# A change to a kernel

A Trainium2 kernel in raw Bass. Each change is traced through the code before it is run; then its result is given, and at the end why.

## The inputs

The reference program's inputs, by name, type and shape:

~~~text
x: float32 [32, 128, 256]
ctx_1024: float32 [32, 128, 256]
L0_xattn_igate_w: float32 [8, 768]
L0_xattn_igate_b: float32 [8]
L0_xattn_fgate_w: float32 [8, 768]
L0_xattn_fgate_b: float32 [8]
L0_xattn_out_w: float32 [256]
L0_ffn_gate_w: float32 [256, 8]
L0_ffn_w1: float32 [8, 256, 1024]
L0_ffn_b1: float32 [8, 1024]
L0_ffn_w2: float32 [8, 1024, 256]
L0_ffn_b2: float32 [8, 256]
~~~

## The kernel

This version passes the check below. Parts that the changes do not touch are left out, as marked.

~~~python
from contextlib import ExitStack
import concourse.bass as bass
from concourse import mybir
ALU = mybir.AluOpType
ACT = mybir.ActivationFunctionType
AX = mybir.AxisListType.X
F32 = mybir.dt.float32
F16 = mybir.dt.float16
BF16 = mybir.dt.bfloat16
I32 = mybir.dt.int32
P = 128
R = 2 * P
# ... lines 13 to 17 left out
class Chain:
    def __init__(self, sem, per_step):
        self.sem, self.per_step, self.base, self.n = sem, per_step, 0, 0
    def begin(self, step, n=0):
        self.base, self.n = step * self.per_step, n
    def inc(self, ins):
        self.n += 1
        ins.then_inc(self.sem, 1)
    def wait(self, eng):
        eng.wait_ge(self.sem, self.base + self.n)
    def link(self, eng, ins):
        self.inc(ins)
        self.wait(eng)
    def end(self, n=None):
        assert self.n == (self.per_step if n is None else n), (self.n, self.per_step)
def build(nc, x, ctx_in, igate_w, igate_b, fgate_w, fgate_b, out_w, gate_w, w1, b1, w2, b2, out):
    NB, S, D = x.shape
    NH = igate_b.shape[0]
    DH = D // NH
    HG = P // DH
    KC = D // P
    NE, _, F = w1.shape
    FC = F // P
    SB = 4
    NSTEP = NB // SB
    T = NB * S
    G = SB * NH
    QK_SCALE = float(DH) ** -0.5
    assert S == P and D == KC * P and NH == KC * HG and NSTEP % 2 == 0
# ... lines 47 to 58 left out
    LATE_BIG = NBIG - EARLY
    assert NT == NBIG + NE - 1 and R == 2 * P and NE % 2 == 0
# ... lines 61 to 67 stand in the diff
    ctx_dram = ctx_in.rearrange("(g j) s d -> g s j d", j=SB)
    out_dram = out.rearrange("(g j) s d -> g s j d", j=SB)
# ... lines 70 to 76 left out
    with ExitStack() as ctx:
        def sb(name, shape, dt=F32):
            return ctx.enter_context(nc.sbuf_tensor(name, shape, dt))
        def sem(name):
            return ctx.enter_context(nc.semaphore(name))
# ... lines 82 to 88 left out
        vaug = sb("v_centred_and_one", [P, 2, SB, NH, DH + 1])
        qkT = sb("q_and_k_halves", [P, 2, SB, 2, 2 * KC, P], F16)
        E = sb("decay_slots", [P, SB, NH, P])
        Hs = sb("h_slots", [P, SB, NH, DH + 1])
        work = sb("work", [P, SB, D])
        stage = sb("weight_stage", [P, 2, PW])
        ident = sb("ident", [P, P])
# ... lines 96 to 98 left out
        low = sb("low", [3 * G, 1])
        ident_h = sb("ident_bf16", [P, P], BF16)
        minus_h = sb("minus_ident_f16", [P, P], F16)
        never = sb("minus_big_above", [P, P], BF16)
# ... lines 103 to 109 stand in the diff
        wraw = E[0:2 * NH, 0, :, :].rearrange("p a c -> p (a c)")[:, 0:3 * D]
        wgr = E[:, 2, 0, 0:6 * KC * NH].rearrange("p (c o) -> p c o", c=3 * KC)
        graw = E[:, 3, 0, 0:2 * NH].rearrange("p (a h) -> p a h", a=2)
        b1raw = E[0:NE * FC, 1, 0, :]
        gwr = E[:, 3, 1, 0:KC * NE].rearrange("p (k e) -> p k e", k=KC)
        wg = sb("gate_w_halves", [P, 2, 2 * KC, 2 * NH], F16)
# ... lines 116 to 152 left out
        nb2 = sb("minus_mean_rstd_x1", [P, SB])
        gs = sb("gates", [P, SB, 2, NH])
# ... lines 155 to 163 stand in the diff
        hv = sb("h_var", [P, G])
        hln = ssq
        ht = sb("h_newton", [P, G])
        hy = sb("h_rstd", [P, G])
# ... lines 168 to 185 left out
        zeros = v_old[:, SB * NH * (DH + 1) - ROW:]
# ... lines 187 to 190 left out
        ps_s = ctx.enter_context(nc.psum_tensor("scores", [P, HG, 512], F32))
        ps_h = ctx.enter_context(nc.psum_tensor("pv", [P, 512], F32))
        ps_m = ctx.enter_context(nc.psum_tensor("gate_bank", [P, 512], F32))
        ps_x = ctx.enter_context(nc.psum_tensor("route_bank", [P, 512], F32))
# ... lines 195 to 202 stand in the diff
        s_held = sem("held")
        s_const = sem("const_in")
# ... lines 205 to 216 left out
        s_pick = [sem(f"pick{n}_steps") for n in range(2)]
# ... lines 218 to 225 left out
        c_dn = Chain(sem("dve_next"), DVE_NEXT)
        c_dh = Chain(sem("dve_here"), DVE_HERE)
        c_an = Chain(sem("act_next"), ACT_NEXT)
        c_ah = Chain(sem("act_here"), ACT_HERE)
        c_dl = Chain(sem("dve_last"), DVE_LAST)
        c_cho = Chain(sem("dve_choose"), DVE_CHOOSE)
        c_rec = Chain(sem("dve_records"), DVE_RECORDS)
        c_al = Chain(sem("act_last"), ACT_LAST)
        c_a2 = Chain(sem("act_second"), 1)
        c_ax = Chain(sem("act_log_f"), 1)
        c_dg = Chain(sem("dve_gates"), DVE_GATES)
# ... lines 237 to 254 left out
        s_cs = sem("log_f_summed")
# ... lines 256 to 266 stand in the diff
        s_cm = sem("c_ready")
# ... lines 268 to 289 left out
        def number(step):
            return step[0] * 2 + step[1]
        def some(step, n):
            return not (isinstance(step[0], int) and number(step) < n)
# ... lines 294 to 297 left out
        S0, S1, S2, S3 = (divmod(g, 2) for g in range(4))
# ... lines 299 to 346 left out
        with nc.Block() as block:
            @block.sync
            def _(sp):
# ... lines 350 to 354 left out
                def weights(step, n):
                    g, half, q = number(step), n % 2, n // 2
                    if n >= 2 or some(step, 1):
                        sp.wait_ge(s_lo, g * 4 + (n - 1))
                        sp.sem_inc(s_held, 1)
# ... lines 360 to 363 left out
                def load_x(step):
                    g = number(step)
                    if some(step, 1):
                        sp.wait_ge(s_tq, g * SB)
                        sp.sem_inc(s_held, 1)
                    sp.dma_start(xin[:, :, :], xs_dram[g]).then_inc(s_x, 16)
                def load_ctx(step):
                    g = number(step)
                    if some(step, 1):
                        sp.wait_ge(s_tq, g * SB)
                        sp.sem_inc(s_held, 1)
                        sp.wait_ge(s_vm, g * 2)
                        sp.sem_inc(s_held, 1)
                    sp.dma_start(ctxb[:, :, :], ctx_dram[g]).then_inc(s_ctx, 16)
                def load_residual(step):
                    g = number(step)
                    if some(step, 1):
                        sp.wait_ge(s_xf, g * SB)
                        sp.sem_inc(s_held, 1)
                        sp.wait_ge(s_xo, g * 16)
                        sp.sem_inc(s_held, 1)
                    sp.dma_start(xres[:, :, :], xs_dram[g]).then_inc(s_xr, 16)
                def write_x1(step):
                    g = number(step)
                    sp.wait_ge(s_x1, g + 1)
                    sp.sem_inc(s_held, 1)
# ... lines 390 to 406 left out
                def clear(row):
                    sp.dma_start(table[row, :].rearrange("(b p) w -> p b w", p=P),
                                 zeros.unsqueeze(1).broadcast_to([P, R // P, ROW])).then_inc(s_clear, 16)
# ... lines 410 to 457 left out
                sp.wait_ge(s_lo, 4 * NSTEP)
                for k in range(3):
                    load(Turn(0, 0), k)
                sp.wait_ge(s_pv, (NSTEP - 1) * SB)
                load(Turn(0, 0), 3)
                load_residual(LAST)
                sp.wait_ge(s_s, (NSTEP - 1) * SB)
# ... lines 465 to 477 left out
                for p in range(2):
                    for done in s_sc[p]:
                        sp.wait_ge(done, (NSTEP // 2) * SCATTERED)
# ... lines 481 to 484 left out
                sp.wait_ge(s_xo, 16 * NSTEP)
            @block.gpsimd
            def _(pool):
                pool.sem_inc(s_af, FREE0)
                pool.memset(ident[:, :], 0.0).then_inc(s_c0, 1)
# ... lines 490 to 502 left out
                pool.memset(low[:, :], -3e38).then_inc(s_cp, 1)
# ... lines 504 to 535 left out
                def scatter(step):
                    g = number(step)
                    if some(step, 2):
                        for done in s_sc[step[1]]:
                            pool.wait_ge(done, step[0] * SCATTERED)
                            pool.sem_inc(s_held, 1)
# ... lines 542 to 547 left out
                    pool.sem_inc(s_held, 1)
                    for j in range(SB):
                        for k in range(2):
                            if j:
                                pool.wait_ge(s_sc[step[1]][k], step[0] * SCATTERED + j * 16)
                                pool.sem_inc(s_held, 1)
# ... lines 554 to 564 left out
                def add_rows(tr):
                    k = tr.slot(-1)
                    for b in range(tr.rows(-1) // P):
                        pool.wait_ge(s_y, tr.t * 2 + (Y0 - 1 + b))
                        pool.sem_inc(s_held, 1)
                        pool.indirect_dma_start(out_rows, bass.IndirectOffsetOnAxis(ap=ids[:, k, b:b + 1], axis=0),
                                                yo[k][:, b, :], None, bounds_check=T - 1, oob_is_err=False,
                                                compute_op=ALU.add).then_inc(s_add, 16)
                    halves = max(tr.t - NBIG, 0) if isinstance(tr.t, int) else 0
                    pool.wait_ge(s_add, tr.t * (16 * 2) - 16 * halves)
                    pool.sem_inc(s_af, 1)
                def turn(tr, first, left):
                    add_rows(tr)
                pool.wait_ge(s_pv, (NSTEP - 1) * SB)
# ... lines 579 to 588 left out
                pool.wait_ge(s_xo, 16 * NSTEP)
                late_turns(pool, turn)
            @block.scalar
            def _(act):
# ... lines 593 to 597 left out
                def rsqrt_guess(var, ln, y, chain, ready, done, count):
                    act.wait_ge(ready, count)
                    chain.link(act, act.activation(ln, var, ACT.Ln))
                    act.activation(y, ln, ACT.Exp, scale=-0.5).then_inc(done, 1)
# ... lines 602 to 611 left out
                def x1_normed(step, j):
# ... lines 613 to 618 left out
                    act.activation(xfn[:, step[1], j, 0:D], xres[:, j, :], ACT.Identity, scale=rs2[:, j:j + 1],
                                   bias=nb2[:, j:j + 1]).then_inc(s_xf, 1)
                def turned(step, j):
                    g = number(step)
                    act.wait_ge(s_tq, g * SB + j + 1)
                    if j == 0 and some(step, 2):
# ... lines 625 to 635 left out
                def log_sigmoid(step):
                    g = number(step)
                    act.wait_ge(s_na, g + 1)
                    c_ax.begin(g)
                    c_ax.link(act, act.activation(ex1[:, :, :], nabs[:, :, :], ACT.Exp))
                    act.activation(lsg[:, :, :], ex1[:, :, :], ACT.Ln, bias=1.0).then_inc(s_ln, 1)
                    c_ax.end()
                def exp_minus_max(step):
                    g = number(step)
                    act.wait_ge(s_mld, g + 1)
                    if some(step, 2):
                        act.wait_ge(s_hve, g - 1)
# ... lines 648 to 654 stand in the diff
                    if r == 0 and some(step, 1):
                        act.wait_ge(s_pv, g * SB + (j + 1 - SB))
                    act.wait_ge(s_ar, g * (2 * SB) + (2 * j + r + 1))
                    act.activation(E[:, j, HG * r:HG * r + HG, :].rearrange("p c s -> p (c s)"), ps_t[:, :],
                                   ACT.Exp).then_inc(s_ee, 1)
                def weights_high(step, n):
# ... lines 661 to 667 left out
                    act.activation(dst, stage[:, half, :], ACT.Copy, scale=W_SCALE).then_inc(s_hi, 1)
                def h_out(step, j):
                    g = number(step)
                    act.wait_ge(s_pv, g * SB + j + 1)
                    if j == 0 and some(step, 1):
                        act.wait_ge(s_x1, g)
                    h = ps_h[:, 0:NH * (DH + 1)].rearrange("p (h e) -> p h e", h=NH)
                    act.activation(Hs[:, j, :, :], h, ACT.Copy)
                    act.activation(work[:, j, :].rearrange("p (h e) -> p h e", h=NH), h[:, :, 0:DH],
                                   ACT.Square).then_inc(s_hev, 1)
                def h_guess(step):
                    c_ah.begin(number(step))
                    rsqrt_guess(hv[:, :], hln[:, :], hy[:, :], c_ah, s_hve, s_hy, number(step) + 1)
                    c_ah.end()
# ... lines 682 to 705 left out
                def body(last, step, nxt, after):
# ... lines 707 to 740 left out
                    if nxt is not None:
                        weights_high(nxt, 2)
                        decay(nxt, 0, 0)
                    if after is not None:
                        q_low(after, 1)
                    if step is not None:
                        h_guess(step)
                    if after is not None:
                        turned(after, 2)
# ... lines 750 to 766 left out
                        v_out(after, 1)
                    if last is not None:
                        second_gate(last)
                    if nxt is not None:
                        exp_minus_max(nxt)
                        decay(nxt, 2, 0)
                        h_out(nxt, 0)
                        decay(nxt, 2, 1)
                    if after is not None:
# ... lines 776 to 781 left out
                def first_steps():
# ... lines 783 to 813 left out
                    q_low(S1, 1)
                    q_low(S1, 2)
                    q_low(S1, 3)
                    decay(S0, 1, 0)
                    v_out(S1, 0)
                    decay(S0, 1, 1)
                    exp_minus_max(S0)
                    next_guess(S2)
                    decay(S0, 2, 0)
                    weights_high(S0, 3)
                    v_out(S1, 1)
# ... lines 825 to 841 left out
                    decay(S1, 0, 0)
                    q_low(S2, 0)
                    turned(S2, 2)
                    q_low(S2, 1)
                    decay(S1, 0, 1)
                    h_guess(S0)
                    turned(S2, 3)
                    q_low(S2, 2)
                    q_low(S2, 3)
                    v_out(S2, 0)
                    decay(S1, 1, 0)
                    exp_minus_max(S1)
                    weights_high(S1, 3)
                    decay(S1, 1, 1)
                    weights_high(S2, 0)
                    v_out(S2, 1)
# ... lines 858 to 882 left out
                    decay(S2, 0, 0)
                    turned(S3, 2)
                    q_low(S3, 0)
                    q_low(S3, 1)
                    h_guess(S1)
                    xf_turned(S0, 1)
                    turned(S3, 3)
                    decay(S2, 0, 1)
# ... lines 891 to 898 left out
                    log_sigmoid(S3)
                    v_out(S3, 1)
                    weights_high(S3, 0)
                    decay(S2, 2, 1)
                    exp_minus_max(S2)
                    second_gate(S0)
                    x1_guess(S1)
                    h_out(S2, 0)
                    decay(S2, 3, 0)
                first_steps()
                run_steps(body, act)
                def gelu(tr, expert, q, first):
# ... lines 911 to 913 left out
                    for n in range(FQ):
                        f = q * FQ + n
                        ins = act.activation(hf[:, f * R:f * R + tr.rows(0)],
                                             ps_s[:, q, n * R:n * R + tr.rows(0)],
                                             ACT.Gelu, bias=b1T[:, bass.ds(expert, 1), f], scale=1.0 / W_SCALE)
                    ins.then_inc(s_ge, 1)
                def turn(tr, first, left):
                    if not left > 0:
# ... lines 922 to 978 left out
            def _(pe):
# ... lines 980 to 982 left out
                def turn(step, j):
# ... lines 984 to 991 left out
                    for c in range(KC):
                        pe.matmul(ps_s[:, j, c * P:(c + 1) * P], xin[:, j, c * P:(c + 1) * P], ident[:, :],
                                  is_transpose=True, start=(c == 0), stop=False)
                    for c in range(KC):
                        ins = pe.matmul(ps_s[:, j, (KC + c) * P:(KC + c + 1) * P], ctxb[:, j, c * P:(c + 1) * P],
                                        ident[:, :], is_transpose=True, start=False, stop=(c == KC - 1))
                    ins.then_inc(s_tq, 1)
                def q_left(step, j):
                    pe.wait_ge(s_te, number(step) * SB + j + 1)
                    pe.matmul(ps_s[:, j, :], minus_h[:, :], qkT[:, step[1], j, 0, :, :].rearrange("p c t -> p (c t)"),
                              start=False, stop=True, skip_group_check=True).then_inc(s_qs, 1)
                def xf_left(step, r):
                    pe.wait_ge(s_xe, number(step) * (SB // 2) + r + 1)
                    pe.matmul(ps_x[:, :], minus_h[:, :], xT[:, 0, 2 * r:2 * r + 2, :, :].rearrange("p j c t -> p (j c t)"),
                              start=False, stop=True, skip_group_check=True).then_inc(s_xs, 1)
                def decay_args(step, j, r):
                    g = number(step)
                    if j == 0 and r == 0:
                        pe.wait_ge(s_sp, g + 1)
                    if j + r or some(step, 1):
                        pe.wait_ge(s_ee, g * (2 * SB) + (2 * j + r))
                    first = j * NH + r * HG
                    pe.matmul(ps_t[:, :], parts[:, step[1], 0, :],
                              pick[:, first:first + HG].unsqueeze(2).broadcast_to([3 * G, HG, P]),
                              start=True, stop=False)
                    for u in range(HG):
                        pe.matmul(ps_t[:, u * P:(u + 1) * P],
                                  unpick[:, first + u:first + u + 1].broadcast_to([3 * G, P]),
                                  parts[:, step[1], 1, :], start=False, stop=False)
                    pe.matmul(ps_t[:, :], ident_h[:, :], never[:, :].unsqueeze(1).broadcast_to([P, HG, P]),
                              start=False, stop=True).then_inc(s_ar, 1)
# ... lines 1023 to 1029 stand in the diff
                    for j in range(SB):
                        for c in range(2 * KC):
                            for n, (a, b) in enumerate(HALVES):
                                ins = pe.matmul(ps_m[:, j * 2 * NH:(j + 1) * 2 * NH], qkT[:, step[1], j, a, c, :],
                                                wg[:, b, c, :], start=(c == 0 and n == 0),
                                                stop=(c == 2 * KC - 1 and n == 2))
                    ins.then_inc(s_gt, 1)
# ... lines 1037 to 1053 stand in the diff
                        turned = 1 if isinstance(g, int) and g == NSTEP - 1 else 2
                        pe.wait_ge(s_ql, g * SB + turned * SB)
                    if j or some(step, 1):
                        pe.wait_ge(s_cm, g * SB + j)
                    for u in range(KC):
                        for n, (a, b) in enumerate(HALVES):
                            for k in range(HG):
                                r = slice(DH * k, DH * k + DH)
                                ins = pe.matmul(ps_s[:, k, u * P:(u + 1) * P], qkT[r, step[1], j, a, KC + u, :],
                                                qkT[r, step[1], j, b, u, :], start=(n == 0), stop=(n == 2))
                    ins.then_inc(s_s, 1)
                def stream(n):
                    for _ in range(n):
                        pe.matmul(ps_h[:, :], ident_h[:, :], never[:, :].unsqueeze(1).broadcast_to([P, SB, P]),
                                  start=True, stop=True)
                def stream_between(step, n):
                    g = number(step)
                    if some(step, 1):
                        pe.wait_ge(s_hev, g * SB)
                        stream(n)
                def bank_free(step, j):
                    g = number(step)
                    if j or some(step, 1):
                        pe.wait_ge(s_hev, g * SB + j)
                    if j == 0:
                        centred = 1 if g == NSTEP - 1 else 2
# ... lines 1080 to 1083 left out
                def centre(step, r):
# ... lines 1085 to 1092 left out
                    for n in range(2):
                        j = 2 * r + n
                        pe.matmul(ps_h[:, n * D:n * D + D], ident[:, :], ctxb[:, j, :], start=True, stop=False)
                        for c in range(KC):
                            for a in range(2):
                                ins = pe.matmul(ps_h[:, n * D + c * P:n * D + c * P + P], qkT[:, step[1], j, a, KC + c, :],
                                                meanw[:, :], start=False, stop=(c == KC - 1 and a == 1))
                    ins.then_inc(s_vm, 1)
                def times_v(step, j):
# ... lines 1102 to 1104 left out
                    for u in range(KC):
                        for k in range(HG):
# ... lines 1107 to 1110 left out
                            ins = pe.matmul(ps_h[:, h * (DH + 1):(h + 1) * (DH + 1)], E[:, j, k * KC + u, :],
                                            vaug[:, step[1], j, h, :], start=True, stop=True)
                    ins.then_inc(s_pv, 1)
                def turn_xf(step, r):
# ... lines 1115 to 1122 left out
                    for j in range(2):
                        for c in range(KC):
                            ins = pe.matmul(ps_x[:, (j * KC + c) * P:(j * KC + c + 1) * P],
                                            xfn[:, step[1], 2 * r + j, c * P:(c + 1) * P], ident[:, :],
                                            is_transpose=True, start=(j == 0 and c == 0), stop=(j == 1 and c == KC - 1))
                    ins.then_inc(s_xt, 1)
                def logits(step):
                    g = number(step)
                    pe.wait_ge(s_xl, g * (SB // 2) + SB // 2)
                    for j in range(SB):
                        for c in range(KC):
                            for n, (a, b) in enumerate(HALVES):
                                ins = pe.matmul(ps_log[:, j, :], xT[:, a, j, c, :], gw[:, b, c, :],
                                                start=(c == 0 and n == 0), stop=(c == KC - 1 and n == 2))
                    ins.then_inc(s_lg, 1)
                def ranks(step):
# ... lines 1139 to 1147 left out
                    for j in range(SB):
                        for k in range(2):
                            ins = pe.matmul(ps_tot, ones[:, :], chosen[:, k, j, :], start=(j == 0 and k == 0),
                                            stop=(j == SB - 1 and k == 1))
                    ins.then_inc(s_rk, 1)
                def turn_weights():
                    pe.wait_ge(s_const, 16 * (2 * HG + 5))
                    for c in range(3 * KC):
                        ins = pe.transpose(ps_x[:, 16 * c:16 * c + 16], wraw[:, c * P:(c + 1) * P],
                                           ident[0:2 * NH, 0:2 * NH])
                    ins = pe.transpose(ps_x[:, 256:256 + NE * FC], b1raw, ident[0:NE * FC, 0:NE * FC])
                    ins.then_inc(s_wt, 1)
                def body(last, step, nxt, after):
# ... lines 1161 to 1164 left out
                    if nxt is not None:
                        log_f_sum(nxt)
# ... lines 1167 to 1176 left out
                        turn(after, 1)
                    if step is not None:
# ... lines 1179 to 1186 stand in the diff
                        q_left(after, 1)
# ... lines 1188 to 1193 stand in the diff
                        xf_left(last, 1)
                    if after is not None:
# ... lines 1196 to 1235 left out
                def first_steps():
# ... lines 1237 to 1248 left out
                    log_f_sum(S0)
# ... lines 1250 to 1256 left out
                    q_left(S1, 1)
                    turn(S1, 3)
# ... lines 1259 to 1265 stand in the diff
                    gates(S1)
                    decay_args(S0, 2, 0)
# ... lines 1268 to 1277 left out
                    log_f_sum(S1)
                    times_v(S0, 2)
# ... lines 1280 to 1288 stand in the diff
                    decay_args(S1, 0, 1)
# ... lines 1290 to 1304 left out
                    log_f_sum(S2)
# ... lines 1306 to 1314 left out
                    times_v(S1, 3)
# ... lines 1316 to 1322 stand in the diff
                    decay_args(S2, 0, 1)
# ... lines 1324 to 1345 left out
                def turn_rows(tr, ahead):
                    pe.wait_ge(s_gx[tr.slot(ahead)], tr.landed(ahead))
                    for c in range(KC):
                        for b in range(tr.rows(ahead) // P):
                            ins = pe.transpose(ps_xt[:, c * R + b * P:c * R + b * P + P],
                                               xg[tr.slot(ahead)][:, b, c * P:(c + 1) * P], ident[:, :])
                    ins.then_inc(s_xT, 1)
                def layer1(tr, expert, first, quarters=range(4)):
                    for f in range(quarters[0] * FQ, (quarters[-1] + 1) * FQ):
# ... lines 1355 to 1358 left out
                        for a, parts in ((0, (0, 1)), (1, (0,))):
                            for k in range(KC):
                                w = w1s[:, bass.ds(expert, 1), a, k, f * P:(f + 1) * P].rearrange("p a f -> p (a f)")
                                for b in parts:
                                    ins = pe.matmul(o, w, xh[:, tr.slot(0) % 2, b, k, 0:tr.rows(0)], start=(n == 0),
                                                    stop=(n == 3 * KC - 1))
                                    n += 1
                        if f % FQ == FQ - 1:
                            ins.then_inc(s_l1, 1)
                def layer2(tr, expert, quarters=range(4)):
                    k = tr.slot(-1)
                    for f in range(quarters[0] * FQ, (quarters[-1] + 1) * FQ):
                        if f % FQ == 0:
                            pe.wait_ge(s_hh, tr.t * 4 + (f // FQ - 3))
                        for n, (a, b) in enumerate(HALVES):
                            w = w2s[:, bass.ds(expert, 1), b, f, :].rearrange("p a d -> p (a d)")
                            for c in range(tr.rows(-1) // P):
                                ins = pe.matmul(ps_y[k % 2][:, c * D:(c + 1) * D],
# ... lines 1377 to 1379 left out
                    if quarters[-1] == 3:
                        ins.then_inc(s_l2, 1)
                def expert_of(t):
                    return pe.value_load(exi[0:1, bass.ds(t, 1)], min_val=0, max_val=NE - 1)
                def tile_turn(tr, first, left, beside=()):
# ... lines 1385 to 1391 left out
                    if left > 0:
                        expert = expert_of(tr.t)
                        pe.wait_ge(s_xh, tr.t + 1)
                        if left > 1:
# ... lines 1396 to 1404 left out
                pe.sem_inc(s_l2, L20)
# ... lines 1406 to 1410 left out
                pe.wait_ge(s_ee, NSTEP * (2 * SB))
                turn_rows(Turn(0, 0), 0)
                stream_before(last, 3, 3)
# ... lines 1414 to 1420 stand in the diff
                tile_turn(Turn(0, 4), False, NT, ((turn_xf, last, 0), (xf_left, last, 0), (turn_xf, last, 1),
# ... lines 1422 to 1428 left out
            def _(dve):
                dve.wait_ge(s_cp, 21)
                def refine(c, var, y, t):
                    c.link(dve, dve.tensor_tensor(t, y, y, ALU.mult))
                    c.link(dve, dve.scalar_tensor_tensor(out=t, in0=t, scalar=-0.5, in1=var, op0=ALU.mult, op1=ALU.mult))
                    c.link(dve, dve.scalar_tensor_tensor(out=y, in0=t, scalar=1.5, in1=y, op0=ALU.add, op1=ALU.mult))
                def stats(c, src, parts, mean_var, var_eps, ready):
                    for j in range(SB):
                        c.inc(dve.bn_stats(parts[:, j, :], src[:, j, :]))
                    c.wait(dve)
                    dve.sem_inc(s_held, 1)
                    for j in range(SB):
                        c.inc(dve.bn_aggr(mean_var[:, j, :], parts[:, j, :]))
                    c.wait(dve)
                    dve.tensor_scalar(var_eps[:, :], mean_var[:, :, 1], LN_EPS, None, ALU.add).then_inc(ready, 1)
                def next_stats(step):
                    c_dn.begin(number(step))
                    dve.wait_ge(s_x, (number(step) + 1) * 16)
                    stats(c_dn, xin[:, :, :], st, mv, ve, s_ve)
                    c_dn.end(8)
                def next_norm(step):
                    g = number(step)
                    dve.wait_ge(s_rs, g + 1)
                    c_dn.begin(g, 8)
# ... lines 1453 to 1455 left out
                    c_dn.end()
                def gate_bias(step):
                    g = number(step)
                    c_dg.begin(g)
                    f = gs[:, :, 1, :]
                    dve.wait_ge(s_gt, g + 1)
                    bias = gbias[:, :, :].rearrange("p a h -> p (a h)").unsqueeze(1).broadcast_to([P, SB, 2 * NH])
                    c_dg.link(dve, dve.scalar_tensor_tensor(
# ... lines 1464 to 1469 stand in the diff
                    g = number(step)
                    f = gs[:, :, 1, :]
                    dve.wait_ge(s_ln, g + 1)
                    dve.scalar_tensor_tensor(out=lsg[:, :, :], in0=f, scalar=0.0, in1=lsg[:, :, :], op0=ALU.min,
                                             op1=ALU.subtract).then_inc(s_ls, 1)
                def next_a(step):
                    g = number(step)
# ... lines 1477 to 1484 stand in the diff
                                      ALU.subtract).then_inc(s_a, 1)
                def running_max(step):
# ... lines 1487 to 1521 stand in the diff
                    e, k = g, q
# ... lines 1523 to 1527 left out
                    dve.scalar_tensor_tensor(out=lo, in0=stage[:, half, :], scalar=W_SCALE, in1=hi, op0=ALU.mult,
                                             op1=ALU.subtract).then_inc(s_lo, 1)
# ... lines 1530 to 1536 left out
                def h_norm(step):
                    g, c = number(step), c_dh
                    c.begin(g)
                    dve.wait_ge(s_hev, g * SB + SB)
                    dve.wait_ge(s_en, g + 1)
                    sq = work[:, :, :].rearrange("p j (h e) -> p (j h) e", h=NH)
                    c.inc(dve.tensor_reduce(ssq[:, :], sq, AX, ALU.add))
# ... lines 1544 to 1552 left out
                    dve.scalar_tensor_tensor(out=hv[:, :], in0=ssq[:, :], scalar=1.0 / DH, in1=hv[:, :],
                                             op0=ALU.mult, op1=ALU.add).then_inc(s_hve, 1)
                    c.end(5)
                def h_scaled(step):
# ... lines 1557 to 1562 left out
                    dve.tensor_tensor(sq, h, hy[:, :].unsqueeze(2).broadcast_to([P, G, DH]), ALU.mult).then_inc(s_ho, 1)
                    c.end()
                def h_weighted(step):
                    dve.wait_ge(s_ho, number(step) + 1)
                    dve.tensor_tensor(work[:, :, :], work[:, :, :],
                                      outw[:, :].unsqueeze(1).broadcast_to([P, SB, D]), ALU.mult).then_inc(s_hw, 1)
                def x1_of(step):
# ... lines 1570 to 1572 left out
                    dve.tensor_tensor(xres[:, :, :], xres[:, :, :], work[:, :, :], ALU.add).then_inc(s_x1, 1)
# ... lines 1574 to 1608 left out
                def early_counts():
                    dve.wait_ge(s_tq, NSTEP * SB)
                    dve.wait_ge(s_vm, 2 * NSTEP)
                    dve.tensor_tensor(cnt1[:, :], fill[:, :], ebase[:, :], ALU.subtract).then_inc(s_one, 1)
                def records(step):
# ... lines 1614 to 1625 left out
                    for k in range(2):
                        ins = dve.tensor_tensor(prod[:, k, :, :], chosen[:, k, :, :], rsum[:, :, :], ALU.mult)
# ... lines 1628 to 1662 left out
                def constants():
# ... lines 1664 to 1673 left out
                    c_cd.wait(dve)
                    c_cd.link(dve, dve.tensor_tensor(wgr[:, KC:2 * KC, :], wgr[:, KC:2 * KC, :],
                                                     wgr[:, 2 * KC:3 * KC, :], ALU.add))
                    c_cd.link(dve, dve.tensor_scalar(wg[:, 0, :, :], wgr[:, 0:2 * KC, :], W_SCALE, None, ALU.mult))
                    c_cd.link(dve, dve.scalar_tensor_tensor(out=wg[:, 1, :, :], in0=wgr[:, 0:2 * KC, :], scalar=W_SCALE,
                                                            in1=wg[:, 0, :, :], op0=ALU.mult, op1=ALU.subtract))
                    c_cd.link(dve, dve.tensor_scalar(gw[:, 0, :, :], gwr, W_SCALE, None, ALU.mult))
                    c_cd.link(dve, dve.scalar_tensor_tensor(out=gw[:, 1, :, :], in0=gwr, scalar=W_SCALE,
                                                            in1=gw[:, 0, :, :], op0=ALU.mult, op1=ALU.subtract))
                    dve.sem_inc(s_cd, 1)
                def body(last, step, nxt, after):
# ... lines 1685 to 1696 left out
                    if nxt is not None:
                        next_a(nxt)
# ... lines 1699 to 1705 stand in the diff
                        weights_low(nxt, 2)
                    if step is not None:
# ... lines 1708 to 1730 left out
                def first_steps():
# ... lines 1732 to 1739 left out
                    next_a(S0)
                    next_norm(S1)
# ... lines 1742 to 1748 stand in the diff
                    c_of(S0, 1)
                    gate_bias(S1)
# ... lines 1751 to 1755 left out
                    c_of(S0, 3)
                    weights_low(S1, 1)
# ... lines 1758 to 1764 stand in the diff
                    c_of(S1, 0)
                    x1_of(S0)
# ... lines 1767 to 1779 left out
                    split(S2)
# ... lines 1781 to 1787 stand in the diff
                    c_of(S2, 0)
# ... lines 1789 to 1797 left out
                def late_list0():
# ... lines 1799 to 1806 left out
                    c.link(dve, dve.tensor_tensor(cntf[:, big], fill[:, :], base2[:, :], ALU.subtract))
                    c.link(dve, dve.tensor_scalar(cnti[:, big], cntf[:, big], float(P - 1), None, ALU.add))
# ... lines 1809 to 1865 left out
                def row_fields(tr, ahead):
# ... lines 1867 to 1876 left out
                    dve.tensor_tensor(gate[:, k, :], xg[k][:, :, F_SECOND], part[:, k, :], ALU.subtract).then_inc(s_id, 1)
                def split_rows(tr, ahead):
# ... lines 1879 to 1884 left out
                    dve.tensor_tensor(lo, src, hi, ALU.subtract).then_inc(s_xh, 1)
                def split_gelu(tr, q):
# ... lines 1887 to 1892 left out
                    dve.tensor_tensor(lo, src, hi, ALU.subtract).then_inc(s_hh, 1)
                def gate_rows(tr, expert):
                    k = tr.slot(-1)
                    dve.wait_ge(s_l2, tr.t + L20)
                    for b in range(tr.rows(-1) // P):
                        dve.scalar_tensor_tensor(
                            out=yo[k][:, b, :], in0=ps_y[k % 2][:, b * D:(b + 1) * D], scalar=1.0 / W_SCALE,
                            in1=b2r[:, bass.ds(expert, 1), :].rearrange("p a d -> p (a d)"), op0=ALU.mult,
                            op1=ALU.add).then_inc(s_yb, 1)
# ... lines 1902 to 1905 left out
                    if tr.rows(-1) < R:
                        dve.sem_inc(s_yb, 1)
                        dve.wait_ge(s_y, tr.t * 2 + (Y0 - 1))
                        dve.sem_inc(s_y, 1)
# ... lines 1910 to 1931 left out
                dve.sem_inc(s_y, Y0)
# ... lines 1933 to 1981 left out
~~~

## The check

Each version is built for the chip and then run in the instruction-level simulator with its race detector on. The run must end, and the outputs must be finite and agree with the reference within bounds. A version can fail by a data race, a semaphore race, a deadlock, NaN or inf, wrong values, a read of memory that it has not written, or a refusal by the build. The simulator fills memory that was never written with NaN and refuses most reads of bytes that still belong to an earlier tile. The race detector takes semaphore waits and drains, with what follows from them, as order. Queue order serves between TensorE's matmuls and transposes, except in the row-tile case below; on another engine it does not order a compute instruction's write after an earlier compute instruction's read, whatever the distance. It also counts as data races, when nothing orders them, two engines on one PSUM bank and 32-partition quadrant, reads included; two matmuls from different row tiles of one tiling mode into one bank and quadrant; and two Pool instructions in which different Q7 cores both read or both write the same 16 partitions, the cores being counted from each operand's start partition. A wait on an engine's compute instruction covers its earlier compute instructions. Most reads of SBUF or PSUM bytes last written under another tensor's name are refused, padding included.

## Change 1, to the kernel above

~~~diff
--- before.py
+++ after.py
@@ -61,7 +61,7 @@
     LOOP_FIRST = EARLY // 4
     assert EARLY_STEPS * SB * S * 2 // R - (NE - 1) >= EARLY and EARLY == 4 * LOOP_FIRST + 1
     HALVES = ((0, 0), (0, 1), (1, 0))
-    DVE_NEXT, DVE_GATES, DVE_HERE, DVE_LAST, ACT_NEXT, ACT_HERE, ACT_LAST = 11, 2, 8, 8, 1, 1, 1
+    DVE_NEXT, DVE_GATES, DVE_HERE, DVE_LAST, ACT_NEXT, ACT_HERE, ACT_LAST = 11, 1, 8, 8, 1, 1, 1
     DVE_CHOOSE, DVE_RECORDS = 9, 7
     DVE_SPLIT = 3
     xs_dram = x.rearrange("(g j) s d -> g s j d", j=SB)
@@ -103,7 +103,7 @@
         meanw = sb("minus_mean_of_head", [P, P], F16)
         pick = sb("pick_head", [3 * G, G], BF16)
         unpick = sb("minus_pick_head", [3 * G, G], BF16)
-        runs = sb("a_and_running_max", [3 * G, 2, P])
+        left = sb("a_and_running_max_left", [2 * G, 2, P])
         parts = sb("three_parts", [3 * G, 2, 2, P], BF16)
         outw = sb("out_w_rows", [P, D])
         gbias = sb("gate_bias_rows", [P, 2, NH])
@@ -155,9 +155,7 @@
         nabs = sb("minus_abs_f", [P, SB, NH])
         ex1 = sb("exp_f", [P, SB, NH])
         lsg = sb("log_sigmoid", [P, SB, NH])
-        csb = sb("log_f_sum", [P, G])
         acol = sb("i_minus_sum", [P, 3, G])
-        mld = sb("max_log_d", [P, G])
         en = sb("exp_minus_max", [P, 2, SB, NH])
         ssq = sb("square_sum", [P, G])
         nrm = sb("normalizer", [P, SB, NH])
@@ -195,8 +193,7 @@
         ps_t = ctx.enter_context(nc.psum_tensor("turn_bank", [P, 512], F32))
         ps_gate = ps_m[:, 0:G * 2].rearrange("p (j a h) -> p j a h", j=SB, a=2)
         ps_cs = ps_m[:, 64:64 + G]
-        ps_aT = ps_m[0:3 * G, 128:128 + P]
-        ps_ab = ps_m[:, 256:256 + G]
+        ps_runs = ps_m[0:3 * G, 128:128 + 2 * P].rearrange("p (w t) -> p w t", w=2)
         ps_log = ps_x[:, 0:SB * NE].rearrange("p (j e) -> p j e", j=SB)
         ps_rank = ps_x[:, 64:64 + SB * NE]
         ps_tot = ps_x[:, 128:128 + NE]
@@ -256,11 +253,10 @@
         s_a = sem("a_ready")
         s_aT = sem("a_turned")
         s_run = sem("running_max_ready")
-        s_ac = sem("a_copied")
         s_sp = sem("parts_ready")
         s_ar = sem("decay_args_ready")
-        s_ab = sem("running_max_turned")
         s_mld = sem("max_log_d_ready")
+        s_gb = sem("gates_biased")
         s_en = sem("exp_minus_max_ready")
         s_ee = sem("decay_ready")
         s_s = sem("scores_ready")
@@ -648,7 +644,7 @@
                     for j in range(SB):
                         ins = act.activation(
                             en[:, step[1], j, :].rearrange("p (u k) -> p k u", u=KC),
-                            mld[:, j * NH:(j + 1) * NH].rearrange("p (k u) -> p k u", u=KC), ACT.Exp, scale=-1.0)
+                            ps_cs[:, j * NH:(j + 1) * NH].rearrange("p (k u) -> p k u", u=KC), ACT.Exp, scale=-1.0)
                     ins.then_inc(s_en, 1)
                 def decay(step, j, r):
                     g = number(step)
@@ -1023,7 +1019,7 @@
                 def gates(step):
                     g = number(step)
                     if some(step, 1):
-                        pe.wait_ge(s_mld, g)
+                        pe.wait_ge(s_gb, g)
                     else:
                         pe.wait_ge(s_cd, 1)
                     pe.wait_ge(s_ql, g * SB + SB)
@@ -1037,17 +1033,20 @@
                 def log_f_sum(step):
                     g = number(step)
                     pe.wait_ge(s_ls, g + 1)
+                    if some(step, 1):
+                        pe.wait_ge(s_en, g)
                     pe.matmul(ps_cs, tri[:, :], lsg[:, :, :].rearrange("p j h -> p (j h)"),
                               start=True, stop=True).then_inc(s_cs, 1)
                 def turn_a(step):
                     g = number(step)
                     pe.wait_ge(s_a, g + 1)
-                    pe.transpose(ps_aT, acol[:, :, :].rearrange("p r g -> p (r g)"), ident[:, :]).then_inc(s_aT, 1)
-                def turn_max(step):
-                    g = number(step)
-                    pe.wait_ge(s_run, g + 1)
-                    pe.sem_inc(s_held, 1)
-                    pe.transpose(ps_ab, runs[2 * G:, 1, :], ident[2 * G:3 * G, 2 * G:3 * G]).then_inc(s_ab, 1)
+                    if some(step, 1):
+                        pe.wait_ge(s_sp, g)
+                    pe.transpose(ps_runs[:, 0, :], acol[:, :, :].rearrange("p r g -> p (r g)"), ident[:, :]).then_inc(s_aT, 1)
+                def add_max(step):
+                    pe.wait_ge(s_sp, number(step) + 1)
+                    pe.matmul(ps_cs, parts[:, step[1], 1, :], pick[:, :], start=False, stop=True,
+                              skip_group_check=True).then_inc(s_mld, 1)
                 def scores(step, j):
                     g = number(step)
                     if j == 0:
@@ -1179,8 +1178,6 @@
                         times_v(step, 3)
                     if after is not None:
                         q_left(after, 0)
-                    if nxt is not None:
-                        turn_max(nxt)
                     if last is not None:
                         turn_xf(last, 1)
                     if after is not None:
@@ -1188,6 +1185,7 @@
                     if nxt is not None:
                         stream_between(nxt, 1)
                         decay_args(nxt, 0, 0)
+                        add_max(nxt)
                     if after is not None:
                         turn(after, 2)
                     if last is not None:
@@ -1259,7 +1257,7 @@
                     q_left(S1, 2)
                     decay_args(S0, 1, 0)
                     q_left(S1, 3)
-                    turn_max(S0)
+                    add_max(S0)
                     centre(S1, 0)
                     scores(S0, 0)
                     decay_args(S0, 1, 1)
@@ -1280,9 +1278,9 @@
                     turn_a(S1)
                     turn(S2, 0)
                     times_v(S0, 3)
-                    turn_max(S1)
                     turn(S2, 1)
                     decay_args(S1, 0, 0)
+                    add_max(S1)
                     q_left(S2, 0)
                     turn(S2, 2)
                     q_left(S2, 1)
@@ -1316,7 +1314,7 @@
                     turn(S3, 1)
                     turn(S3, 2)
                     decay_args(S2, 0, 0)
-                    turn_max(S2)
+                    add_max(S2)
                     q_left(S3, 0)
                     turn(S3, 3)
                     q_left(S3, 1)
@@ -1414,7 +1412,7 @@
                 times_v(last, 3)
                 tile_turn(Turn(0, 0), True, NT, ((turn_xf, sixth, 0), (xf_left, sixth, 0), (turn_xf, sixth, 1)))
                 pe.wait_ge(s_hev, NSTEP * SB)
-                pe.wait_ge(s_mld, NSTEP)
+                pe.wait_ge(s_en, NSTEP)
                 tile_turn(Turn(0, 1), False, NT, ((xf_left, sixth, 1), (logits, sixth)))
                 tile_turn(Turn(0, 2), False, NT, (None, (ranks, sixth)))
                 tile_turn(Turn(0, 3), False, NT)
@@ -1464,6 +1462,8 @@
                         out=gs[:, :, :, :].rearrange("p j a h -> p j (a h)"),
                         in0=ps_gate.rearrange("p j a h -> p j (a h)"), scalar=1.0 / W_SCALE, in1=bias,
                         op0=ALU.mult, op1=ALU.add))
+                    c_dg.end()
+                    dve.sem_inc(s_gb, 1)
                     dve.scalar_tensor_tensor(out=nabs[:, :, :], in0=f, scalar=-1.0, in1=f, op0=ALU.mult,
                                              op1=ALU.min).then_inc(s_na, 1)
                 def log_f(step):
@@ -1477,8 +1477,6 @@
                     dve.wait_ge(s_cs, g + 1)
                     if some(step, 1):
                         dve.wait_ge(s_aT, g)
-                    c_dg.begin(g, 1)
-                    c_dg.inc(dve.tensor_copy(csb[:, :], ps_cs))
                     gates_i = gs[:, :, 0, :].unsqueeze(1).broadcast_to([P, 3, SB, NH])
                     sums = ps_cs.rearrange("p (j h) -> p j h", j=SB).unsqueeze(1).broadcast_to([P, 3, SB, NH])
                     dve.tensor_tensor(acol[:, :, :].rearrange("p r (j h) -> p r j h", j=SB), gates_i, sums,
@@ -1487,35 +1485,22 @@
                     g = number(step)
                     dve.wait_ge(s_aT, g + 1)
                     if some(step, 1):
-                        dve.wait_ge(s_ab, g)
                         dve.wait_ge(s_sp, g)
-                    dve.tensor_copy(runs[:, 0, :], ps_aT).then_inc(s_ac, 1)
-                    dve.tensor_tensor_scan(runs[:, 1, :], ps_aT, low[:, :].broadcast_to([3 * G, P]), -3e38, ALU.max,
+                    dve.tensor_tensor_scan(ps_runs[:, 1, :], ps_runs[:, 0, :], low[:, :].broadcast_to([3 * G, P]), -3e38, ALU.max,
                                            ALU.max).then_inc(s_run, 1)
                 def split(step):
                     g, c = number(step), c_ds
                     c.begin(g)
                     dve.wait_ge(s_run, g + 1)
-                    dve.wait_ge(s_ac, g + 1)
                     if some(step, 2):
                         dve.wait_ge(s_ar, (g * SB - SB) * 2)
                     to = parts[:, step[1], :, :]
-                    c.link(dve, dve.tensor_copy(to, runs[:, :, :]))
-                    left = runs[0:2 * G, :, :]
-                    c.link(dve, dve.tensor_tensor(left, left, to[0:2 * G, :, :], ALU.subtract))
-                    c.link(dve, dve.tensor_copy(to[0:2 * G, :, :], left))
+                    c.link(dve, dve.tensor_copy(to, ps_runs))
+                    c.link(dve, dve.tensor_tensor(left[:, :, :], ps_runs[0:2 * G, :, :], to[0:2 * G, :, :], ALU.subtract))
+                    c.link(dve, dve.tensor_copy(to[0:2 * G, :, :], left[:, :, :]))
                     rest = to[G:2 * G, :, :]
-                    dve.tensor_tensor(rest, runs[G:2 * G, :, :], rest, ALU.subtract).then_inc(s_sp, 1)
+                    dve.tensor_tensor(rest, left[G:2 * G, :, :], rest, ALU.subtract).then_inc(s_sp, 1)
                     c.end()
-                def max_log_decay(step):
-                    g = number(step)
-                    dve.wait_ge(s_ab, g + 1)
-                    if some(step, 1):
-                        dve.wait_ge(s_en, g)
-                    c_dg.begin(g, 2)
-                    c_dg.wait(dve)
-                    dve.tensor_tensor(mld[:, :], csb[:, :], ps_ab, ALU.add).then_inc(s_mld, 1)
-                    c_dg.end()
                 def weights_low(step, n):
                     g, half, q = number(step), n % 2, n // 2
                     dve.wait_ge(s_hi, g * 4 + n + 1)
@@ -1699,7 +1684,6 @@
                         weights_low(nxt, 1)
                         running_max(nxt)
                         split(nxt)
-                        max_log_decay(nxt)
                     if step is not None:
                         h_norm(step)
                     if nxt is not None:
@@ -1742,7 +1726,6 @@
                     running_max(S0)
                     split(S0)
                     weights_low(S0, 2)
-                    max_log_decay(S0)
                     c_of(S0, 0)
                     next_stats(S2)
                     weights_low(S0, 3)
@@ -1758,7 +1741,6 @@
                     running_max(S1)
                     split(S1)
                     weights_low(S1, 2)
-                    max_log_decay(S1)
                     h_norm(S0)
                     h_scaled(S0)
                     h_weighted(S0)
@@ -1781,7 +1763,6 @@
                     weights_low(S2, 1)
                     weights_low(S2, 2)
                     h_norm(S1)
-                    max_log_decay(S2)
                     h_scaled(S1)
                     h_weighted(S1)
                     x1_of(S1)
~~~

### Trace

1. Hunks in order.
 - DVE_GATES goes from 2 to 1.
 - `runs` [3G,2,P] becomes `left` [2G,2,P]; `csb` and `mld` go.
 - PSUM: `ps_aT` and `ps_ab` become `ps_runs`, columns 128..383 of `ps_m`, 3G partitions.
 - Semaphores: `s_ac` and `s_ab` go, `s_gb` arrives.
 - ScalarE's `exp_minus_max` reads `ps_cs` in PSUM instead of `mld` in SBUF.
 - `gates` waits `s_gb >= g` instead of `s_mld >= g`.
 - `log_f_sum` gains `s_en >= g`; `turn_a` gains `s_sp >= g`; `turn_max` becomes `add_max`, a matmul with `start=False` into `ps_cs` that increments `s_mld`.
 - PE call lists: `turn_max` out, `add_max` in. The tail waits `s_en` instead of `s_mld`.
 - DVE: `gate_bias` ends its chain and increments `s_gb`; `next_a` drops its copy; `running_max` scans PSUM to PSUM; `split` reads PSUM; `max_log_decay` and its calls go.

2. Shapes. `ps_h[:, n * D:n * D + D]` for n = 0, 1 in a 512-column bank, and `ps_t` of 512 columns viewed as HG blocks of P, fit D = 256, KC = 2, HG = 4, NH = 8, G = 32. So `ps_gate` takes columns 0..63, `ps_cs` 64..95 and `ps_runs` 128..383 on partitions 0..95, all in the one bank `ps_m`.

3. Chain counts. `gate_bias` does `c_dg.begin(g)`, one `link`, then `end()`, which asserts 1 == 1. `dve.sem_inc(s_gb, 1)` follows the link's wait, so it means the gate read has finished. The only other users of `c_dg`, in `next_a` and `max_log_decay`, are removed. The count agrees.

4. Operand rules on DVE. The scan has one PSUM input (`ps_runs[:, 0, :]`) and one SBUF input (`low`), with F32 output to PSUM. `tensor_tensor(left, ps_runs[0:2G], to[0:2G])` has one PSUM input. The Trainium skill allows at most one PSUM tensor input, and 4-byte writes to PSUM. Both are legal. The last `split` line has two SBUF inputs, both starting at partition 32, the same quadrant.

5. Does `split` read anything unwritten? Slot 0 of `ps_runs` is written by `turn_a` (awaited through `s_aT`), slot 1 by the scan (awaited through `s_run`). `left` is written by the linked subtraction before the copy and the last line read it. The arithmetic is the earlier three-part split with `left` no longer in place. Every read has its writer.

6. What did the old wait of `gates` hold? `s_mld >= g` came from `max_log_decay`, DVE's last read of `ps_m` for the previous step, and ScalarE never touched that bank. In the new code the last reader of `ps_m` for a step is ScalarE in `exp_minus_max`, finishing at `s_en`. `gates` waits only `s_gb >= g`, met as soon as the previous step's gate bias is read, and `s_ql >= g * SB + SB`. Neither names `s_en`.

7. Run the first trips. On PE the printed order is `q_left(S1, 3)`, `add_max(S0)`, `centre(S1, 0)`, `scores(S0, 0)`, `decay_args(S0, 1, 1)`, `gates(S1)`, `decay_args(S0, 2, 0)`. For S1, g = 1, so `gates(S1)` waits `s_gb >= 1` and `s_ql >= 8`. `decay_args(S0, 1, 1)` waits `s_ee >= 3`, that is, `decay(S0, 1, 0)` finished.
 On ScalarE the order is `q_low(S1, 1)`, `q_low(S1, 2)`, `q_low(S1, 3)`, `decay(S0, 1, 0)`, `v_out(S1, 0)`, `decay(S0, 1, 1)`, `exp_minus_max(S0)`. This last waits `s_mld >= 1` and reads columns 64..95 of `ps_m` on all four quadrants.

8. Could another wait order them? Gate bias for S0 precedes `s_a`, so `s_gb` is 1 long before. The body of `q_low` is left out, but its S1 calls stand before `decay(S0, 1, 0)` on ScalarE, ahead of the read. `centre` has unprinted waits, yet it feeds `v_out(S1, 0)`, which also stands ahead of `exp_minus_max(S0)`; a wait on that read there would be circular. `scores(S0, 0)` needs `s_ql`, no more. In the other direction, `decay(S0, 1, 1)` waits `s_ar >= 4`, posted by the instruction before `gates(S1)`, so it does not imply that gates has ended.
 So PE writes columns 0..63 of `ps_m` on all partitions while ScalarE may be reading columns 64..95, with no order either way. The Trainium skill's PSUM page states that TensorE writes and ScalarE reads on one bank and quadrant collide even at disjoint columns. This is a bank conflict in step 0.

9. Other waits round the bank. `log_f_sum` does wait `s_en >= g`, but it comes after `gates` of the same step, too late for this write. `turn_a` waits `s_sp >= g`, and `add_max` waits `s_sp >= g + 1`, which covers DVE's reads in `split` before PE writes again; that part closes. The tail's `s_en >= NSTEP` covers the final ScalarE read.

10. Does `add_max` add? `log_f_sum` has `start=True` and sets bits on columns 64..95 in four quadrants. `turn_a` then transposes into partitions 0..95 of the same bank through `pe.transpose`, whose flag is not printed; its repeated use in `turn_rows` without any flag suggests that it starts a fresh group. Such a start clears the whole bank's bits over quadrants 0..2, by the skill's zero-region rule. `add_max` with `start=False` would then overwrite in those quadrants and add only in quadrant 3, so `ps_cs` would lose the log-f sum for tokens 0..95. The effect passes through `en` into the normalizer. `h_norm` divides out much of that scale, so how far the outputs would move is unclear.

11. Deadlock. `add_max` waits on `s_sp`, from `split`, which needs only `turn_a` earlier on PE; `exp_minus_max` comes later on ScalarE. In `body`, `decay_args(nxt, 0, 0)` already needs the same `s_sp`. No cycle appears in the printed lines.

12. Ranking. The unordered pair `gates(S1)` against `exp_minus_max(S0)` is met in the first steps and needs no value comparison. The cleared written bits would only show as values at the end. The forecast is a data race in the form of a PSUM bank conflict on `ps_m`, with wrong values as the second suspicion.

Verdict before the run: it fails with a data race (chance of passing: 4 in 100).

### Result

The version failed with a data race.

~~~text
PsumBankConflict: PSUM bank conflict (core 0): Activation READ(gate_bank) and the earlier PE WRITE(gate_bank) both use PSUM bank 5, partitions 0-31, and nothing orders them: the earlier instruction is PE instruction #202 and engine Activation is only synchronized with PE instructions through #176.
Prior Instruction I-4815 :  PE Matmult out=[dt.float32@gate_bank_set+32:[[512, 128], [1, 16]]] in=[dt.float16@gate_w_halves_set+64:[[128, 128], [1, 16]], dt.float16@q_and_k_halves_set+6144:[[8192, 128], [1, 128]]] start_tensor_calc=False stop_tensor_calc=False tile_size=(128, 128) tile_position=(0, 0) 
Current Instruction I-1701 : ACT Activation wait:S[max_log_d_ready]>=1 out=[dt.float32@exp_minus_max_set:[[64, 128], [1, 4], [4, 2]]] in=[dt.float32@gate_bank_set+64:[[512, 128], [1, 8]], 0, -1, 0] func=ActivationFunctionType.Exp 
~~~

## Trying a fix

Steps 7 and 8 found it: PE #202, a `gates(S1)` matmul, versus ScalarE's `max_log_d_ready` read, synchronized only through #176. `gates` needs `s_en`; log-sigmoid for S3 precedes `exp_minus_max(S2)`, so those reads must move earlier. Step 10's likely bit clearing in `turn_a` is mended too.

~~~diff
--- before.py
+++ after.py
@@ -738,4 +738,5 @@
                         weights_high(nxt, 2)
                         decay(nxt, 0, 0)
+                        exp_minus_max(nxt)
                     if after is not None:
                         q_low(after, 1)
@@ -765,5 +766,4 @@
                         second_gate(last)
                     if nxt is not None:
-                        exp_minus_max(nxt)
                         decay(nxt, 2, 0)
                         h_out(nxt, 0)
@@ -837,4 +837,5 @@
                     turned(S2, 1)
                     decay(S1, 0, 0)
+                    exp_minus_max(S1)
                     q_low(S2, 0)
                     turned(S2, 2)
@@ -847,5 +848,4 @@
                     v_out(S2, 0)
                     decay(S1, 1, 0)
-                    exp_minus_max(S1)
                     weights_high(S1, 3)
                     decay(S1, 1, 1)
@@ -878,4 +878,5 @@
                     turned(S3, 1)
                     decay(S2, 0, 0)
+                    exp_minus_max(S2)
                     turned(S3, 2)
                     q_low(S3, 0)
@@ -897,5 +898,4 @@
                     weights_high(S3, 0)
                     decay(S2, 2, 1)
-                    exp_minus_max(S2)
                     second_gate(S0)
                     x1_guess(S1)
@@ -1021,4 +1021,5 @@
                     if some(step, 1):
                         pe.wait_ge(s_gb, g)
+                        pe.wait_ge(s_en, g)
                     else:
                         pe.wait_ge(s_cd, 1)
@@ -1043,5 +1044,6 @@
                     if some(step, 1):
                         pe.wait_ge(s_sp, g)
-                    pe.transpose(ps_runs[:, 0, :], acol[:, :, :].rearrange("p r g -> p (r g)"), ident[:, :]).then_inc(s_aT, 1)
+                    pe.matmul(ps_runs[:, 0, :], acol[:, :, :].rearrange("p r g -> p (r g)"), ident[:, :],
+                              is_transpose=True, start=False, stop=True, skip_group_check=True).then_inc(s_aT, 1)
                 def add_max(step):
                     pe.wait_ge(s_sp, number(step) + 1)
~~~

`s_en` orders each gate write after ScalarE's read. Each moved read follows `decay` of block 0,0, whose PE arguments directly precede `add_max`; its `s_hve` count is met earlier, so no cycle is visible. The transpose with `start=False` overwrites clear columns and leaves the bits of `ps_cs` set, so `add_max` adds. Left-out call lists, a hidden deadlock and the group check on the transpose remain risks, but the printed order favours passing. Chance of passing: 77 in 100.

The patched version passed the check.

The run confirms that the whole patch passes; it was not run on a chip. It cures the fault: `gates` now waits for ScalarE's read. The printed lists show the need to move a read only for `exp_minus_max(S2)`; for `body` it rests on call lists that are left out, and `exp_minus_max(S1)` already stood ahead of `log_sigmoid(S2)`. The older `s_gb` wait is left redundant, since `s_en` already follows the gate-bias read. No run tested the moved calls or the `turn_a` hunk alone, and the bit clearing was a guess at an unprinted flag.

## Why change 1 failed

The deciding rule is the check's: two engines on one PSUM bank and quadrant need an order, whatever the columns. Before the change ScalarE read `mld` in SBUF, and `gates` waited `s_mld`, posted by DVE's last read of the bank. On a chip such an overlap is a fault too: the Trainium skill's PSUM page reports `PSUM_COLLISION` and wrong data for readers (not run here).

The trace in hindsight. Steps 6 to 8 decided it: the old wait lost its meaning. Step 11 is inexact: from the third step on `split` also waits `s_ar`, besides what `turn_a` leads to, but earlier `decay_args` on PE post it, so no cycle follows. Recounted: `s_ql` 8, `s_ee` 3, `s_ar` 4 and columns 64..95 all hold. Step 9 passes over one more pair: nothing printed orders DVE's read of the bank in `gate_bias(S2)` against ScalarE's read in `exp_minus_max(S1)`, and two reads count as well. The patch orders that pair too, since `gate_bias` waits for `gates` through `s_gt`.

Step 8 rests on left-out lines for `q_low`, `centre` and `v_out`; the message settles that none orders the pair. Step 10 guesses the unprinted start flag of `pe.transpose`, and that `h_norm` absorbs most of the scale; neither run settles either. The patched version lacks that hazard: `turn_a` uses `start=False`, and the starts in `gates` and `log_f_sum` have cleared its columns' bits beforehand.

To carry over. When a change makes another engine read a PSUM bank directly, take each access that another engine makes to that bank in the same quadrants, read or write, at any column. Check that a wait, a drain or a chain of them orders it against the new read; a wait that led back to the former last reader may not.
